# A change to a kernel

A Trainium2 kernel in Tile. Each change is traced through the code before it is run; then its result is given, and at the end why.

## The inputs

From the reference program:

~~~python
kernel_name = 'mk_decoder_preln_d1_seqx_r4_682b52'
~~~

The reference program's inputs, by name, type and shape:

~~~text
x: float32 [8, 512, 256]
ctx_1024: float32 [8, 64, 256]
mask_BxSxS2_if1: int32 [8, 512, 64]
L0_attn_w_qkv: float32 [768, 256]
L0_attn_w_out: float32 [256, 256]
L0_xattn_Wq: float32 [256, 256]
L0_xattn_bq: float32 [256]
L0_xattn_Wk: float32 [256, 256]
L0_xattn_bk: float32 [256]
L0_xattn_Wv: float32 [256, 256]
L0_xattn_bv: float32 [256]
L0_xattn_Wo: float32 [256, 256]
L0_xattn_bo: float32 [256]
L0_ffn_Wqkv: float32 [768, 256]
L0_ffn_bqkv: float32 [768]
L0_ffn_Wo: float32 [256, 256]
L0_ffn_bo: float32 [256]
L0_ffn_g1: float32 [256]
L0_ffn_be1: float32 [256]
L0_ffn_g2: float32 [256]
L0_ffn_be2: float32 [256]
L0_ffn_Wg: float32 [8, 256]
L0_ffn_W1: float32 [8, 256, 1024]
L0_ffn_b1: float32 [8, 1024]
L0_ffn_W2: float32 [8, 1024, 256]
L0_ffn_b2: float32 [8, 256]
~~~

## The kernel

This version passes the check below.

~~~python
from contextlib import ExitStack
import concourse.bass as bass
import concourse.tile as tile
from concourse import mybir
from concourse._compat import with_exitstack
F32 = mybir.dt.float32
I32 = mybir.dt.int32
AF = mybir.ActivationFunctionType
ALU = mybir.AluOpType
AX = mybir.AxisListType
PSUM = bass.MemoryType.PSUM
B, S, D = 8, 512, 256
P = 128
NC = S // P
H, HD = 16, 16
NKC = 64
PRE = 16
FH, FHD = 4, 64
E, DF = 8, 1024
NFC = DF // P
GP = P // B
NG = 4
NBLK = S // (GP * NG)
EPS = 1e-5
NEG = -1e30
C_ID, C_PREV, C_PREV1, C_BM, C_FM, C_REP, C_REV, C_MISC = (0, 128, 384, 640, 768, 896, 1024, 1032)
C_N = 1036
@with_exitstack
def decoder_kernel(ctx: ExitStack, tc: tile.TileContext, a: dict, out: bass.AP):
    nc = tc.nc
    dram = ctx.enter_context(tc.tile_pool(name="dram", bufs=1, space=bass.MemoryType.DRAM))
    const = ctx.enter_context(tc.tile_pool(name="const", bufs=1))
    small = ctx.enter_context(tc.tile_pool(name="small", bufs=4))
    ps_a = ctx.enter_context(tc.tile_pool(name="ps_a", bufs=4, space=PSUM))
    ps_t = ctx.enter_context(tc.tile_pool(name="ps_t", bufs=2, space=PSUM))
    ps_m = ctx.enter_context(tc.tile_pool(name="ps_m", bufs=2, space=PSUM))
    x2d = dram.tile([B, S, D], F32, name="x2d")
    cst = const.tile([P, C_N], F32, name="cst")
    nc.sync.dma_start(cst, a["consts"])
    ident = cst[:, C_ID : C_ID + P]
    blk = cst[:, C_BM : C_BM + P]
    mask_e = cst[:, C_MISC : C_MISC + 1]
    mask_o = cst[:, C_MISC + 1 : C_MISC + 2]
    nhalf = const.tile([P, NG], F32, name="nhalf")
    nc.gpsimd.memset(nhalf, -0.5)
    def row_bcast(pool, name):
        t = pool.tile([P, D], F32, name="bc_" + name)
        nc.sync.dma_start(t, a[name].partition_broadcast(P))
        return t
    def col(pool, ap, n, name):
        t = pool.tile([P, n], F32, name="col_" + name)
        nc.sync.dma_start(t, ap.rearrange("(c p) -> p c", p=P), allow_slow_non_contiguous=True)
        return t
    def weights(pool, name):
        n = a[name].shape[1]
        t = pool.tile([P, 2, n], F32, name="w_" + name)
        nc.sync.dma_start(t, a[name].rearrange("(k p) o -> p k o", p=P))
        return t
    def layernorm(dst, src):
        st = small.tile([P, NG, 6], F32, tag="st")
        mv = small.tile([P, NG, 2], F32, tag="mv")
        rs = small.tile([P, NG], F32, tag="rs")
        for i in range(NG):
            nc.vector.bn_stats(st[:, i, :], src[:, i, :])
            nc.vector.bn_aggr(mv[:, i, :], st[:, i, :])
        nc.vector.tensor_scalar(rs, mv[:, :, 1], EPS, None, ALU.add)
        nc.gpsimd.tensor_tensor(rs, rs, nhalf, ALU.pow)
        for i in range(NG):
            nc.vector.tensor_scalar(
                dst[:, i, :], src[:, i, :], mv[:, i, 0:1], rs[:, i : i + 1], ALU.subtract, ALU.mult
            )
    def transposed(dst, src):
        for hf in range(2):
            ps = ps_t.tile([P, NG, P], F32, tag="tr")
            for i in range(NG):
                nc.tensor.transpose(ps[:, i, :], src[:, i, hf * P : (hf + 1) * P], ident)
            if hf == 0:
                nc.vector.tensor_copy(dst[:, hf, :], ps.rearrange("p i t -> p (i t)"))
            else:
                nc.scalar.copy(dst[:, hf, :], ps.rearrange("p i t -> p (i t)"))
    def project(w, o0, xT):
        ps = ps_a.tile([P, 512], F32, tag="a")
        for k in range(2):
            nc.tensor.matmul(ps, w[:, k, o0 : o0 + P], xT[:, k, :], start=k == 0, stop=k == 1)
        return ps
    def project_rows(ps, w, o0, xT, t0):
        for k in range(2):
            nc.tensor.matmul(
                ps, xT[:, k, t0 : t0 + P], w[:, k, o0 : o0 + D], start=k == 0, stop=k == 1
            )
    w1p = ctx.enter_context(tc.tile_pool(name="w1p", bufs=1))
    with ExitStack() as p1:
        wp = p1.enter_context(tc.tile_pool(name="wp1", bufs=1))
        act = p1.enter_context(tc.tile_pool(name="act", bufs=1))
        act2 = p1.enter_context(tc.tile_pool(name="act2", bufs=2))
        sp = p1.enter_context(tc.tile_pool(name="sp", bufs=2))
        ptp = p1.enter_context(tc.tile_pool(name="ptp", bufs=4))
        tmp = p1.enter_context(tc.tile_pool(name="tmp", bufs=4))
        def load_x(b):
            xb = act2.tile([P, NC, D], F32, tag="xb", name=f"xb{b}")
            nc.sync.dma_start(xb, a["x"][b].rearrange("(c p) d -> p c d", p=P))
            return xb
        x_next = load_x(0)
        wqkv = weights(wp, "wqkv")
        wout = weights(wp, "wout")
        ctxT = wp.tile([P, 2, B * NKC], F32, name="ctxT")
        nc.sync.dma_start(ctxT, a["ctxT"].rearrange("(k p) t -> p k t", p=P))
        xwk = weights(wp, "xwk")
        xwv = weights(wp, "xwv")
        xwq = weights(wp, "xwq")
        xwo = weights(wp, "xwo")
        xbk = col(wp, a["xbk"], 2, "xbk")
        xbq = col(wp, a["xbq"], 2, "xbq")
        xbv = row_bcast(wp, "xbv")
        xbo = row_bcast(wp, "xbo")
        w1 = w1p.tile([P, E, 2, DF], F32, name="w1")
        for e in range(E):
            nc.gpsimd.dma_start(w1[:, e], a["W1"][e].rearrange("(k p) f -> p k f", p=P))
        kc = wp.tile([P, 2, B * NKC], F32, name="kc")
        for hf in range(2):
            ps = project(xwk, hf * P, ctxT)
            nc.vector.tensor_scalar(kc[:, hf, :], ps, xbk[:, hf : hf + 1], None, ALU.add)
        vc = wp.tile([P, B, H // 2, 2 * HD], F32, name="vc")
        nc.gpsimd.memset(vc, 0.0)
        for b in range(B):
            ps = ps_m.tile([P, 512], F32, tag="m")
            for r in range(2):
                for k in range(2):
                    nc.tensor.matmul(
                        ps[r * 64 : (r + 1) * 64, :D],
                        ctxT[:, k, b * NKC : (b + 1) * NKC],
                        xwv[:, k, :],
                        start=k == 0,
                        stop=k == 1,
                    )
            for r in range(2):
                rows = slice(r * 64, (r + 1) * 64)
                nc.vector.tensor_tensor(
                    vc[rows, b, :, r * HD : (r + 1) * HD],
                    ps[rows, :D].rearrange("p (j d) -> p j d", d=2 * HD)[:, :, r * HD : (r + 1) * HD],
                    xbv[rows].rearrange("p (j d) -> p j d", d=2 * HD)[:, :, r * HD : (r + 1) * HD],
                    ALU.add,
                )
        def self_attention(b, xb):
            xn = act.tile([P, NC, D], F32, tag="xn", name=f"xn{b}")
            layernorm(xn, xb)
            xT = act.tile([P, 2, S], F32, tag="xT", name=f"xT{b}")
            transposed(xT, xn)
            qe = act.tile([P, 2, S], F32, tag="qe", name=f"qe{b}")
            qo = act.tile([P, 2, S], F32, tag="qo", name=f"qo{b}")
            kT = act.tile([P, 2, S], F32, tag="kT", name=f"kT{b}")
            v = act.tile([P, NC, D], F32, tag="v", name=f"v{b}")
            for hf in range(2):
                ps = project(wqkv, hf * P, xT)
                nc.vector.tensor_scalar(qe[:, hf, :], ps, mask_e, 0.25, ALU.mult, ALU.mult)
                nc.vector.tensor_scalar(qo[:, hf, :], ps, mask_o, 0.25, ALU.mult, ALU.mult)
                ps = project(wqkv, D + hf * P, xT)
                nc.scalar.copy(kT[:, hf, :], ps)
            for c2 in range(NC // 2):
                ps = ps_m.tile([P, 2, D], F32, tag="m")
                for i in range(2):
                    project_rows(ps[:, i, :], wqkv, 2 * D, xT, (2 * c2 + i) * P)
                nc.scalar.copy(v[:, 2 * c2 : 2 * c2 + 2, :], ps)
            kg = act.tile([P, 2, P], F32, tag="kg", name=f"kg{b}")
            vg = act.tile([P, 2, P], F32, tag="vg", name=f"vg{b}")
            ps = ps_m.tile([P, 2, P], F32, tag="m")
            for hf in range(2):
                nc.tensor.matmul(
                    ps[:, hf, :],
                    cst[:PRE, C_REP : C_REP + P],
                    v[:PRE, 0, hf * P : (hf + 1) * P],
                    start=True,
                    stop=True,
                )
                nc.vector.tensor_tensor(
                    kg[:, hf, :].rearrange("p (h k) -> p h k", k=PRE),
                    kT[:, hf, :PRE].unsqueeze(1).to_broadcast([P, 8, PRE]),
                    blk.rearrange("p (h k) -> p h k", k=PRE),
                    ALU.mult,
                )
            nc.vector.tensor_tensor(
                vg, ps, blk.unsqueeze(1).to_broadcast([P, 2, P]), ALU.mult
            )
            oT = act.tile([P, 2, S], F32, tag="oT", name=f"oT{b}")
            for c in range(NC):
                for hf in range(2):
                    self_heads(b, c, hf, qe, qo, kT, v, kg, vg, oT)
            for c2 in range(NC // 2):
                ps = ps_m.tile([P, 2, D], F32, tag="m")
                for i in range(2):
                    project_rows(ps[:, i, :], wout, 0, oT, (2 * c2 + i) * P)
                sl = xb[:, 2 * c2 : 2 * c2 + 2, :]
                nc.vector.tensor_tensor(sl, ps, sl, ALU.add)
        def self_heads(b, c, hf, qe, qo, kT, v, kg, vg, oT):
            q0 = c * P
            nk = P if c == 0 else 2 * P
            k0 = q0 + P - nk
            nall = nk + (PRE if c >= 2 else 0)
            m0 = C_PREV1 if c == 1 else C_PREV
            bias = cst[:, m0 + 2 * P - nk : m0 + 2 * P]
            s = sp.tile([P, 8, 2 * P + PRE], F32, tag="s")
            for j in range(4):
                rows = slice(32 * j, 32 * j + 32)
                ps = ps_a.tile([P, 2, nk], F32, tag="a")
                for r, q in enumerate((qe, qo)):
                    nc.tensor.matmul(
                        ps[:, r, :],
                        q[rows, hf, q0 : q0 + P],
                        kT[rows, hf, k0 : k0 + nk],
                        start=True,
                        stop=True,
                    )
                nc.vector.tensor_tensor(
                    s[:, 2 * j : 2 * j + 2, :nk],
                    ps,
                    bias.unsqueeze(1).to_broadcast([P, 2, nk]),
                    ALU.add,
                )
            if c >= 2:
                ps = ps_m.tile([P, 8, PRE], F32, tag="m")
                psf = ps.rearrange("p h k -> p (h k)")
                for r, q in enumerate((qe, qo)):
                    nc.tensor.matmul(
                        psf, q[:, hf, q0 : q0 + P], kg[:, hf, :], start=r == 0, stop=r == 1
                    )
                nc.scalar.copy(s[:, :, nk:nall], ps)
            nm = tmp.tile([P, 8], F32, tag="nm")
            nc.vector.tensor_reduce(nm, s[:, :, :nall], AX.X, ALU.max, negate=True)
            sm = tmp.tile([P, 8], F32, tag="sm")
            for h in range(8):
                nc.scalar.activation(
                    s[:, h, :nall],
                    s[:, h, :nall],
                    AF.Exp,
                    bias=nm[:, h : h + 1],
                    accum_out=sm[:, h : h + 1],
                )
            rc = tmp.tile([P, 8], F32, tag="rc")
            nc.vector.reciprocal(rc, sm)
            rx = tmp.tile([P, 8, HD], F32, tag="rx")
            nc.gpsimd.tensor_copy(rx, rc.unsqueeze(2).to_broadcast([P, 8, HD]))
            nb = nk // P
            pts = []
            for j in range(4):
                pt = ps_t.tile([P, 2, nb, P], F32, tag="tr")
                for r in range(2):
                    for i in range(nb):
                        nc.tensor.transpose(
                            pt[:, r, i, :], s[:, 2 * j + r, i * P : (i + 1) * P], ident
                        )
                pT = ptp.tile([P, 2, nb, P], F32, tag="pT")
                if j % 2 == 0:
                    nc.vector.tensor_copy(pT, pt)
                else:
                    nc.scalar.copy(pT, pt)
                pts.append(pT)
            av = [ps_m.tile([P, P], F32, tag="m", name=f"av{r}") for r in range(2)]
            if c >= 2:
                pg = ps_t.tile([P, P], F32, tag="tr")
                sg = tmp.tile([P, 8, PRE], F32, tag="sg")
                nc.gpsimd.tensor_copy(sg, s[:, :, nk:nall])
                nc.tensor.transpose(pg, sg.rearrange("p h k -> p (h k)"), ident)
                pgT = tmp.tile([P, P], F32, tag="pgT")
                nc.scalar.copy(pgT, pg)
                for r in range(2):
                    nc.tensor.matmul(av[r], vg[:, hf, :], pgT, start=True, stop=False)
            for r in range(2):
                for i in range(nb):
                    for j in range(4):
                        cols = hf * P + 32 * j
                        nc.tensor.matmul(
                            av[r][32 * j : 32 * j + 32, :],
                            v[:, k0 // P + i, cols : cols + 32],
                            pts[j][:, r, i, :],
                            start=c < 2 and i == 0,
                            stop=i == nb - 1,
                        )
            rT = ps_t.tile([P, P], F32, tag="tr")
            nc.tensor.matmul(rT, rx.rearrange("p h d -> p (h d)"), ident, start=True, stop=True)
            t = tmp.tile([P, P], F32, tag="t")
            nc.scalar.activation(t, av[1], AF.Copy, scale=mask_o)
            nc.vector.scalar_tensor_tensor(t, av[0], mask_e, t, ALU.mult, ALU.add)
            nc.vector.tensor_tensor(oT[:, hf, q0 : q0 + P], rT, t, ALU.mult)
        def context_attention(b, xb):
            xn = act.tile([P, NC, D], F32, tag="xn", name=f"yn{b}")
            layernorm(xn, xb)
            xT = act.tile([P, 2, S], F32, tag="xT", name=f"yT{b}")
            transposed(xT, xn)
            nc.gpsimd.tensor_tensor(xb, xb, xbo.unsqueeze(1).to_broadcast([P, NC, D]), ALU.add)
            qe = act.tile([P, 2, S], F32, tag="qe", name=f"xqe{b}")
            qo = act.tile([P, 2, S], F32, tag="qo", name=f"xqo{b}")
            qT = act.tile([P, 2, S], F32, tag="kT", name=f"xqT{b}")
            for hf in range(2):
                ps = project(xwq, hf * P, xT)
                nc.vector.tensor_scalar(
                    qT[:, hf, :], ps, xbq[:, hf : hf + 1], 0.25, ALU.add, ALU.mult
                )
                nc.gpsimd.tensor_scalar(qe[:, hf, :], qT[:, hf, :], mask_e, None, ALU.mult)
                nc.gpsimd.tensor_scalar(qo[:, hf, :], qT[:, hf, :], mask_o, None, ALU.mult)
            mi = act.tile([P, NC, NKC], I32, tag="mi", name=f"mi{b}")
            nc.sync.dma_start(mi, a["mask"][b].rearrange("(c p) k -> p c k", p=P))
            mk = act.tile([P, NC, NKC], F32, tag="mk", name=f"mk{b}")
            nc.vector.tensor_scalar(mk, mi, 0.0, None, ALU.not_equal)
            mb = act.tile([P, NC, NKC], F32, tag="mb", name=f"mb{b}")
            nc.vector.tensor_scalar(mb, mk, -1.0, 1e9, ALU.add, ALU.mult)
            oT = act.tile([P, 2, S], F32, tag="oT", name=f"xoT{b}")
            for c in range(NC):
                q0 = c * P
                s = sp.tile([P, H, NKC], F32, tag="s")
                s5 = s.rearrange("p (f j r) k -> p f j r k", f=2, j=4)
                for j in range(4):
                    rows = slice(32 * j, 32 * j + 32)
                    ps = ps_a.tile([P, 2, 2, NKC], F32, tag="a")
                    for hf in range(2):
                        for r, q in enumerate((qe, qo)):
                            nc.tensor.matmul(
                                ps[:, hf, r, :],
                                q[rows, hf, q0 : q0 + P],
                                kc[rows, hf, b * NKC : (b + 1) * NKC],
                                start=True,
                                stop=True,
                            )
                    for hf in range(2):
                        nc.vector.tensor_tensor(
                            s5[:, hf, j],
                            ps[:, hf],
                            mk[:, c, :].unsqueeze(1).to_broadcast([P, 2, NKC]),
                            ALU.mult,
                        )
                nc.gpsimd.tensor_tensor(
                    s, s, mb[:, c, :].unsqueeze(1).to_broadcast([P, H, NKC]), ALU.add
                )
                mx = tmp.tile([P, H], F32, tag="mx")
                nc.vector.tensor_reduce(mx, s, AX.X, ALU.max)
                nc.gpsimd.tensor_tensor(
                    s, s, mx.unsqueeze(2).to_broadcast([P, H, NKC]), ALU.subtract
                )
                nc.scalar.activation(s, s, AF.Exp)
                sm = tmp.tile([P, H], F32, tag="xsm")
                nc.vector.tensor_reduce(sm, s, AX.X, ALU.add)
                nc.vector.reciprocal(sm, sm)
                nc.gpsimd.tensor_tensor(
                    s, s, sm.unsqueeze(2).to_broadcast([P, H, NKC]), ALU.mult
                )
                av = ps_m.tile([P, 2, P], F32, tag="m")
                for hf in range(2):
                    pt = ps_t.tile([P, 4, P], F32, tag="tr")
                    for j in range(4):
                        h = hf * 8 + 2 * j
                        nc.tensor.transpose(
                            pt[:, j, :], s[:, h : h + 2, :].rearrange("p r k -> p (r k)"), ident
                        )
                    pT = ptp.tile([P, 4, P], F32, tag="pT")
                    if hf == 0:
                        nc.vector.tensor_copy(pT, pt)
                    else:
                        nc.scalar.copy(pT, pt)
                    for j in range(4):
                        nc.tensor.matmul(
                            av[32 * j : 32 * j + 32, hf, :],
                            vc[:, b, hf * 4 + j, :],
                            pT[:, j, :],
                            start=True,
                            stop=True,
                        )
                nc.scalar.copy(oT[:, :, q0 : q0 + P], av)
            for c2 in range(NC // 2):
                ps = ps_m.tile([P, 2, D], F32, tag="m")
                for i in range(2):
                    project_rows(ps[:, i, :], xwo, 0, oT, (2 * c2 + i) * P)
                sl = xb[:, 2 * c2 : 2 * c2 + 2, :]
                nc.vector.tensor_tensor(sl, ps, sl, ALU.add)
        for b in range(B):
            xb = x_next
            if b + 1 < B:
                x_next = load_x(b + 1)
            self_attention(b, xb)
            context_attention(b, xb)
            nc.sync.dma_start(x2d[b].rearrange("(c p) d -> p c d", p=P), xb)
    wp = ctx.enter_context(tc.tile_pool(name="wp2", bufs=1))
    fwqkv = weights(wp, "fwqkv")
    fwo = weights(wp, "fwo")
    fbqkv = col(wp, a["fbqkv"][: 2 * D], 4, "fbqkv")
    fbv = wp.tile([P, D], F32, name="fbv")
    nc.sync.dma_start(fbv, a["fbqkv"][2 * D :].partition_broadcast(P))
    fbo = row_bcast(wp, "fbo")
    g1, be1, g2, be2 = (row_bcast(wp, n) for n in ("g1", "be1", "g2", "be2"))
    wg = weights(wp, "wg")
    b1 = wp.tile([P, E, NFC], F32, name="b1")
    nc.sync.dma_start(b1, a["b1"].rearrange("e (c p) -> p e c", p=P), allow_slow_non_contiguous=True)
    b2 = wp.tile([E, D], F32, name="b2")
    nc.sync.dma_start(b2, a["b2"])
    w2 = wp.tile([P, E, NFC, D], F32, name="w2")
    for e in range(E):
        nc.gpsimd.dma_start(w2[:, e], a["W2"][e].rearrange("(c p) d -> p c d", p=P))
    fx = ctx.enter_context(tc.tile_pool(name="fx", bufs=2))
    fs = ctx.enter_context(tc.tile_pool(name="fs", bufs=2))
    fh = ctx.enter_context(tc.tile_pool(name="fh", bufs=10))
    def over_tiles(row):
        return row.unsqueeze(1).to_broadcast([P, NG, D])
    for n in range(NBLK):
        x2 = fx.tile([P, NG, D], F32, tag="x2", name=f"x2_{n}")
        for g in range(NG):
            p0 = (n * NG + g) * GP
            nc.sync.dma_start(x2[:, g, :], x2d[:, p0 : p0 + GP, :])
        y = fx.tile([P, NG, D], F32, tag="y", name=f"y_{n}")
        layernorm(y, x2)
        xT = fx.tile([P, 2, 512], F32, tag="xT", name=f"fxT_{n}")
        transposed(xT, y)
        nc.gpsimd.tensor_tensor(y, y, over_tiles(fbo), ALU.add)
        qT, kT = [], []
        for hf in range(2):
            ps = project(fwqkv, hf * P, xT)
            t = fh.tile([P, 512], F32, tag="h")
            nc.vector.tensor_scalar(t, ps, fbqkv[:, hf : hf + 1], 0.125, ALU.add, ALU.mult)
            qT.append(t)
            ps = project(fwqkv, D + hf * P, xT)
            t = fh.tile([P, 512], F32, tag="h")
            nc.scalar.activation(t, ps, AF.Identity, bias=fbqkv[:, 2 + hf : 3 + hf])
            kT.append(t)
        vs = []
        for gg in range(NG // 2):
            ps = ps_m.tile([P, 2, D], F32, tag="m")
            for i in range(2):
                project_rows(ps[:, i, :], fwqkv, 2 * D, xT, (2 * gg + i) * P)
            t = fh.tile([P, 2, D], F32, tag="h")
            nc.vector.tensor_tensor(t, ps, fbv.unsqueeze(1).to_broadcast([P, 2, D]), ALU.add)
            vs.append(t)
        for g in range(NG):
            t0 = g * P
            s = fs.tile([P, FH, P], F32, tag="s")
            s4 = s.rearrange("p (f r) t -> p f r t", r=2)
            for r in range(2):
                rows = slice(64 * r, 64 * r + 64)
                ps = ps_a.tile([P, 2, P], F32, tag="a")
                for hf in range(2):
                    nc.tensor.matmul(
                        ps[:, hf, :],
                        qT[hf][rows, t0 : t0 + P],
                        kT[hf][rows, t0 : t0 + P],
                        start=True,
                        stop=True,
                    )
                nc.vector.tensor_tensor(
                    s4[:, :, r, :],
                    ps,
                    cst[:, C_FM : C_FM + P].unsqueeze(1).to_broadcast([P, 2, P]),
                    ALU.add,
                )
            nm = small.tile([P, FH], F32, tag="fnm")
            nc.vector.tensor_reduce(nm, s, AX.X, ALU.max, negate=True)
            sm = small.tile([P, FH], F32, tag="fsm")
            for h in range(FH):
                nc.scalar.activation(
                    s[:, h, :], s[:, h, :], AF.Exp, bias=nm[:, h : h + 1], accum_out=sm[:, h : h + 1]
                )
            nc.vector.reciprocal(sm, sm)
            nc.gpsimd.tensor_tensor(s, s, sm.unsqueeze(2).to_broadcast([P, FH, P]), ALU.mult)
            pt = ps_t.tile([P, FH, P], F32, tag="tr")
            for h in range(FH):
                nc.tensor.transpose(pt[:, h, :], s[:, h, :], ident)
            pT = fs.tile([P, FH, P], F32, tag="pT")
            nc.scalar.copy(pT, pt)
            av = ps_m.tile([P, 2, P], F32, tag="m")
            for h in range(FH):
                hf, r = divmod(h, 2)
                nc.tensor.matmul(
                    av[64 * r : 64 * r + 64, hf, :],
                    vs[g // 2][:, g % 2, h * FHD : (h + 1) * FHD],
                    pT[:, h, :],
                    start=True,
                    stop=True,
                )
            oT = fs.tile([P, 2, P], F32, tag="oT")
            nc.vector.tensor_copy(oT, av)
            ps = ps_m.tile([P, D], F32, tag="m")
            project_rows(ps, fwo, 0, oT, 0)
            nc.vector.tensor_tensor(y[:, g, :], ps, y[:, g, :], ALU.add)
        layernorm(y, y)
        nc.gpsimd.tensor_tensor(y, y, over_tiles(g1), ALU.mult)
        nc.gpsimd.tensor_tensor(y, y, over_tiles(be1), ALU.add)
        yT = fx.tile([P, 2, 512], F32, tag="xT", name=f"fyT_{n}")
        transposed(yT, y)
        ps = ps_m.tile([P, NG, E], F32, tag="m")
        for g in range(NG):
            for k in range(2):
                nc.tensor.matmul(
                    ps[:, g, :], yT[:, k, g * P : (g + 1) * P], wg[:, k, :], start=k == 0, stop=k == 1
                )
        lg = small.tile([P, NG, E], F32, tag="lg")
        nc.vector.tensor_copy(lg, ps)
        top = small.tile([P, NG], F32, tag="top")
        mk = small.tile([P, NG, E], F32, tag="emk")
        for i in range(2):
            nc.vector.tensor_reduce(top, lg, AX.X, ALU.max)
            nc.vector.tensor_tensor(
                mk, lg, top.unsqueeze(2).to_broadcast([P, NG, E]), ALU.is_equal
            )
            if i == 0:
                rev = cst[:, C_REV : C_REV + E].unsqueeze(1).to_broadcast([P, NG, E])
                nc.vector.tensor_tensor(lg, mk, rev, ALU.mult)
        pm = ps_t.tile([E, NG, P], F32, tag="tr")
        for g in range(NG):
            nc.tensor.transpose(pm[:, g, :], mk[:, g, :], ident)
        mT = fh.tile([E, NG, P], F32, tag="h")
        nc.scalar.copy(mT, pm)
        for gg in range(NG // 2):
            ps = ps_m.tile([P, 2, D], F32, tag="m")
            for i in range(2):
                nc.tensor.matmul(ps[:, i, :], mT[:, 2 * gg + i, :], b2, start=True, stop=True)
            sl = y[:, 2 * gg : 2 * gg + 2, :]
            nc.vector.tensor_tensor(sl, ps, sl, ALU.add)
        for e in range(E):
            hs = []
            for f in range(NFC):
                ps = ps_a.tile([P, 512], F32, tag="a")
                for k in range(2):
                    nc.tensor.matmul(
                        ps, w1[:, e, k, f * P : (f + 1) * P], yT[:, k, :], start=k == 0, stop=k == 1
                    )
                h = fh.tile([P, 512], F32, tag="h")
                if f % 2 == 0:
                    nc.scalar.activation(h, ps, AF.Relu, bias=b1[:, e, f : f + 1])
                else:
                    nc.vector.tensor_scalar(h, ps, b1[:, e, f : f + 1], 0.0, ALU.add, ALU.max)
                hs.append(h)
            for g in range(NG):
                ps = ps_m.tile([P, D], F32, tag="m")
                for f in range(NFC):
                    nc.tensor.matmul(
                        ps,
                        hs[f][:, g * P : (g + 1) * P],
                        w2[:, e, f, :],
                        start=f == 0,
                        stop=f == NFC - 1,
                    )
                nc.vector.scalar_tensor_tensor(
                    y[:, g, :], ps, mk[:, g, e : e + 1], y[:, g, :], ALU.mult, ALU.add
                )
        layernorm(y, y)
        nc.gpsimd.tensor_tensor(y, y, over_tiles(g2), ALU.mult)
        nc.gpsimd.tensor_tensor(x2, x2, over_tiles(be2), ALU.add)
        nc.vector.tensor_tensor(y, y, x2, ALU.add)
        for g in range(NG):
            p0 = (n * NG + g) * GP
            nc.sync.dma_start(out[:, p0 : p0 + GP, :], y[:, g, :])
def _constants():
    import numpy as np
    i = np.arange(P)
    c = np.zeros((P, C_N), np.float32)
    c[:, C_ID : C_ID + P] = np.eye(P)
    far = np.float32(NEG)
    cur = np.where(i[None, :] <= i[:, None], 0, far)
    prev = np.where(i[None, :] > i[:, None], 0, far)
    prev1 = np.where((i[None, :] > i[:, None]) | (i[None, :] < PRE), 0, far)
    c[:, C_PREV : C_PREV + 2 * P] = np.concatenate([prev, cur], 1)
    c[:, C_PREV1 : C_PREV1 + 2 * P] = np.concatenate([prev1, cur], 1)
    c[:, C_BM : C_BM + P] = i[:, None] // HD == i[None, :] // HD
    c[:, C_FM : C_FM + P] = np.where(i[:, None] % GP == i[None, :] % GP, 0, far)
    c[:PRE, C_REP : C_REP + P] = i[:PRE, None] == i[None, :] % PRE
    c[:, C_REV : C_REV + E] = np.arange(E, 0, -1)
    c[:, C_MISC] = i // HD % 2 == 0
    c[:, C_MISC + 1] = i // HD % 2 == 1
    return c
def build(nc, arrays):
    args = {
        name: nc.dram_tensor(f"in_{name}", v.shape, mybir.dt.from_np(v.dtype), kind="ExternalInput").ap()
        for name, v in arrays.items()
    }
    out = nc.dram_tensor("out_0", (B, S, D), F32, kind="ExternalOutput").ap()
    with tile.TileContext(nc) as tc:
        decoder_kernel(tc, args, out)
def layout(i):
    import numpy as np
    def t(name):
        return np.ascontiguousarray(np.asarray(i[name]).T)
    def v(name):
        return np.ascontiguousarray(np.asarray(i[name]))
    return {
        "consts": _constants(),
        "x": v("x"),
        "mask": v("mask_BxSxS2_if1"),
        "ctxT": np.ascontiguousarray(v("ctx_1024").reshape(B * NKC, D).T),
        "wqkv": t("L0_attn_w_qkv"),
        "wout": t("L0_attn_w_out"),
        "xwq": t("L0_xattn_Wq"),
        "xbq": v("L0_xattn_bq"),
        "xwk": t("L0_xattn_Wk"),
        "xbk": v("L0_xattn_bk"),
        "xwv": t("L0_xattn_Wv"),
        "xbv": v("L0_xattn_bv"),
        "xwo": t("L0_xattn_Wo"),
        "xbo": v("L0_xattn_bo"),
        "fwqkv": t("L0_ffn_Wqkv"),
        "fbqkv": v("L0_ffn_bqkv"),
        "fwo": t("L0_ffn_Wo"),
        "fbo": v("L0_ffn_bo"),
        "g1": v("L0_ffn_g1"),
        "be1": v("L0_ffn_be1"),
        "g2": v("L0_ffn_g2"),
        "be2": v("L0_ffn_be2"),
        "wg": t("L0_ffn_Wg"),
        "W1": v("L0_ffn_W1"),
        "b1": v("L0_ffn_b1"),
        "W2": v("L0_ffn_W2"),
        "b2": v("L0_ffn_b2"),
    }
def kernel(**inputs):
    import concourse.bacc as bacc
    from concourse.bass_utils import run_bass_kernel_spmd
    arrays = layout(inputs)
    nc = bacc.Bacc("TRN2", target_bir_lowering=False, num_devices=1)
    build(nc, arrays)
    r = run_bass_kernel_spmd(nc, [{f"in_{k}": v for k, v in arrays.items()}], core_ids=[0])
    return r.results[0]["out_0"]
~~~

## The check

Each version is built for the chip and then run in the instruction-level simulator with its race detector on. The run must end, and the outputs must be finite and agree with the reference within bounds. A version can fail by a data race, a semaphore race, a deadlock, NaN or inf, wrong values, a read of memory that it has not written, or a refusal by the build. The simulator fills memory that was never written with NaN and refuses most reads of bytes that still belong to an earlier tile. Tile gives a tile its slot at its first write; tiles of one tag take their slots in the order in which the code first writes them, while other ready work may be reordered; a deadlock over slots is found when the kernel is built.

## Change 1, to the kernel above

~~~diff
--- before.py
+++ after.py
@@ -23,8 +23,13 @@
 NBLK = S // (GP * NG)
 EPS = 1e-5
 NEG = -1e30
+NGRP = S // GP
+NT = (B * S + E * (P - 1)) // P
+ROW = 2 * D + 1
+FAR = 1 << 20
 C_ID, C_PREV, C_PREV1, C_BM, C_FM, C_REP, C_REV, C_MISC = (0, 128, 384, 640, 768, 896, 1024, 1032)
-C_N = 1036
+C_LT, C_TOK, C_POS, C_TILE, C_128, C_SCAN, C_E4 = (1036, 1164, 1196, 1236, 1276, 1308, 1372)
+C_N = 1380
 @with_exitstack
 def decoder_kernel(ctx: ExitStack, tc: tile.TileContext, a: dict, out: bass.AP):
     nc = tc.nc
@@ -35,6 +40,7 @@
     ps_t = ctx.enter_context(tc.tile_pool(name="ps_t", bufs=2, space=PSUM))
     ps_m = ctx.enter_context(tc.tile_pool(name="ps_m", bufs=2, space=PSUM))
     x2d = dram.tile([B, S, D], F32, name="x2d")
+    rows_d = dram.tile([E * B * S, ROW], I32, name="rows_d")
     cst = const.tile([P, C_N], F32, name="cst")
     nc.sync.dma_start(cst, a["consts"])
     ident = cst[:, C_ID : C_ID + P]
@@ -88,7 +94,6 @@
             nc.tensor.matmul(
                 ps, xT[:, k, t0 : t0 + P], w[:, k, o0 : o0 + D], start=k == 0, stop=k == 1
             )
-    w1p = ctx.enter_context(tc.tile_pool(name="w1p", bufs=1))
     with ExitStack() as p1:
         wp = p1.enter_context(tc.tile_pool(name="wp1", bufs=1))
         act = p1.enter_context(tc.tile_pool(name="act", bufs=1))
@@ -113,9 +118,6 @@
         xbq = col(wp, a["xbq"], 2, "xbq")
         xbv = row_bcast(wp, "xbv")
         xbo = row_bcast(wp, "xbo")
-        w1 = w1p.tile([P, E, 2, DF], F32, name="w1")
-        for e in range(E):
-            nc.gpsimd.dma_start(w1[:, e], a["W1"][e].rearrange("(k p) f -> p k f", p=P))
         kc = wp.tile([P, 2, B * NKC], F32, name="kc")
         for hf in range(2):
             ps = project(xwk, hf * P, ctxT)
@@ -386,16 +388,22 @@
     fbo = row_bcast(wp, "fbo")
     g1, be1, g2, be2 = (row_bcast(wp, n) for n in ("g1", "be1", "g2", "be2"))
     wg = weights(wp, "wg")
-    b1 = wp.tile([P, E, NFC], F32, name="b1")
-    nc.sync.dma_start(b1, a["b1"].rearrange("e (c p) -> p e c", p=P), allow_slow_non_contiguous=True)
-    b2 = wp.tile([E, D], F32, name="b2")
-    nc.sync.dma_start(b2, a["b2"])
     w2 = wp.tile([P, E, NFC, D], F32, name="w2")
     for e in range(E):
         nc.gpsimd.dma_start(w2[:, e], a["W2"][e].rearrange("(c p) d -> p c d", p=P))
     fx = ctx.enter_context(tc.tile_pool(name="fx", bufs=2))
     fs = ctx.enter_context(tc.tile_pool(name="fs", bufs=2))
     fh = ctx.enter_context(tc.tile_pool(name="fh", bufs=10))
+    ws = ctx.enter_context(tc.tile_pool(name="ws", bufs=3))
+    mo = ctx.enter_context(tc.tile_pool(name="mo", bufs=2))
+    tb = []
+    for i in range(3):
+        tb.append(wp.tile([P, ROW], F32, name=f"tb{i}"))
+        nc.gpsimd.memset(tb[i], 0.0)
+    ones = wp.tile([P, P], F32, name="ones")
+    nc.gpsimd.memset(ones, 1.0)
+    seen = wp.tile([P, E], F32, name="seen0")
+    nc.gpsimd.memset(seen, 0.0)
     def over_tiles(row):
         return row.unsqueeze(1).to_broadcast([P, NG, D])
     for n in range(NBLK):
@@ -403,7 +411,8 @@
         for g in range(NG):
             p0 = (n * NG + g) * GP
             nc.sync.dma_start(x2[:, g, :], x2d[:, p0 : p0 + GP, :])
-        y = fx.tile([P, NG, D], F32, tag="y", name=f"y_{n}")
+        yr = fx.tile([P, NG, ROW], F32, tag="y", name=f"y_{n}")
+        y = yr[:, :, :D]
         layernorm(y, x2)
         xT = fx.tile([P, 2, 512], F32, tag="xT", name=f"fxT_{n}")
         transposed(xT, y)
@@ -479,6 +488,10 @@
         layernorm(y, y)
         nc.gpsimd.tensor_tensor(y, y, over_tiles(g1), ALU.mult)
         nc.gpsimd.tensor_tensor(y, y, over_tiles(be1), ALU.add)
+        nc.gpsimd.tensor_tensor(yr[:, :, D : 2 * D], x2, over_tiles(be2), ALU.add)
+        nc.vector.tensor_copy(
+            yr[:, :, 2 * D], cst[:, C_TOK + n * NG : C_TOK + (n + 1) * NG]
+        )
         yT = fx.tile([P, 2, 512], F32, tag="xT", name=f"fyT_{n}")
         transposed(yT, y)
         ps = ps_m.tile([P, NG, E], F32, tag="m")
@@ -499,51 +512,156 @@
             if i == 0:
                 rev = cst[:, C_REV : C_REV + E].unsqueeze(1).to_broadcast([P, NG, E])
                 nc.vector.tensor_tensor(lg, mk, rev, ALU.mult)
-        pm = ps_t.tile([E, NG, P], F32, tag="tr")
+        pr = ps_t.tile([P, NG, E], F32, tag="tr")
         for g in range(NG):
-            nc.tensor.transpose(pm[:, g, :], mk[:, g, :], ident)
-        mT = fh.tile([E, NG, P], F32, tag="h")
-        nc.scalar.copy(mT, pm)
-        for gg in range(NG // 2):
-            ps = ps_m.tile([P, 2, D], F32, tag="m")
-            for i in range(2):
-                nc.tensor.matmul(ps[:, i, :], mT[:, 2 * gg + i, :], b2, start=True, stop=True)
-            sl = y[:, 2 * gg : 2 * gg + 2, :]
-            nc.vector.tensor_tensor(sl, ps, sl, ALU.add)
-        for e in range(E):
-            hs = []
-            for f in range(NFC):
-                ps = ps_a.tile([P, 512], F32, tag="a")
+            nc.tensor.matmul(
+                pr[:, g, :], cst[:, C_LT : C_LT + P], mk[:, g, :], start=True, stop=False
+            )
+            nc.tensor.matmul(pr[:, g, :], ones, seen, start=False, stop=True)
+            nseen = small.tile([P, E], F32, tag="seen", name=f"seen{n}_{g}")
+            nc.vector.tensor_tensor(nseen, seen, mk[:, g, :], ALU.add)
+            seen = nseen
+        rk = small.tile([P, NG, E], F32, tag="rk")
+        nc.vector.tensor_tensor(
+            rk, pr, cst[:, C_E4 : C_E4 + E].unsqueeze(1).to_broadcast([P, NG, E]), ALU.add
+        )
+        nc.vector.tensor_tensor(rk, rk, mk, ALU.mult)
+        slot = small.tile([P, NG], F32, tag="slot")
+        nc.vector.tensor_reduce(slot, rk, AX.X, ALU.add)
+        sloti = small.tile([P, NG], I32, tag="sloti")
+        nc.vector.tensor_copy(sloti, slot)
+        for g in range(NG):
+            nc.gpsimd.indirect_dma_start(
+                out=rows_d,
+                out_offset=bass.IndirectOffsetOnAxis(ap=sloti[:, g : g + 1], axis=0),
+                in_=yr[:, g, :].bitcast(I32),
+                in_offset=None,
+            )
+    pn = ps_t.tile([P, E], F32, tag="tr")
+    nc.tensor.matmul(pn, ones, seen, start=True, stop=True)
+    cnt = wp.tile([P, E], F32, name="cnt")
+    nc.vector.tensor_copy(cnt, pn)
+    def by_pairs(n, m, name):
+        return wp.tile([P, n, m], F32, name=name)
+    t8 = by_pairs(E, NGRP, "t8")
+    nc.vector.tensor_tensor(
+        t8,
+        cnt.unsqueeze(2).to_broadcast([P, E, NGRP]),
+        cst[:, C_128 : C_128 + NGRP].unsqueeze(1).to_broadcast([P, E, NGRP]),
+        ALU.is_gt,
+    )
+    nt = wp.tile([P, E], F32, name="nt")
+    nc.vector.tensor_reduce(nt, t8, AX.X, ALU.add)
+    sc = by_pairs(E, E, "sc")
+    nc.vector.tensor_tensor(
+        sc,
+        nt.unsqueeze(1).to_broadcast([P, E, E]),
+        cst[:, C_SCAN : C_SCAN + E * E].rearrange("p (a b) -> p a b", b=E),
+        ALU.mult,
+    )
+    first = wp.tile([P, E], F32, name="first")
+    nc.vector.tensor_reduce(first, sc, AX.X, ALU.add)
+    last = wp.tile([P, E], F32, name="last")
+    nc.vector.tensor_tensor(last, first, nt, ALU.add)
+    tiles = cst[:, C_TILE : C_TILE + NT].unsqueeze(2).to_broadcast([P, NT, E])
+    own = by_pairs(NT, E, "own")
+    nc.vector.tensor_tensor(own, tiles, first.unsqueeze(1).to_broadcast([P, NT, E]), ALU.is_ge)
+    past = by_pairs(NT, E, "past")
+    nc.vector.tensor_tensor(past, tiles, last.unsqueeze(1).to_broadcast([P, NT, E]), ALU.is_ge)
+    ei = wp.tile([P, NT], F32, name="ei")
+    nc.vector.tensor_reduce(ei, past, AX.X, ALU.add)
+    nc.vector.tensor_scalar(ei, ei, float(E - 1), None, ALU.min)
+    eidx = wp.tile([P, NT], I32, name="eidx")
+    nc.vector.tensor_copy(eidx, ei)
+    nc.vector.tensor_tensor(own, own, past, ALU.subtract)
+    off = wp.tile([P, E], F32, name="off")
+    nc.vector.scalar_tensor_tensor(
+        off, first, -float(P), cst[:, C_E4 : C_E4 + E], ALU.mult, ALU.add
+    )
+    end = wp.tile([P, E], F32, name="end")
+    nc.vector.scalar_tensor_tensor(end, first, float(P), cnt, ALU.mult, ALU.add)
+    pos = cst[:, C_POS : C_POS + NT]
+    tmp8 = by_pairs(NT, E, "tmp8")
+    nc.vector.tensor_tensor(tmp8, own, end.unsqueeze(1).to_broadcast([P, NT, E]), ALU.mult)
+    void = wp.tile([P, NT], F32, name="void")
+    nc.vector.tensor_reduce(void, tmp8, AX.X, ALU.add)
+    nc.vector.tensor_tensor(void, pos, void, ALU.is_ge)
+    nc.vector.tensor_scalar(void, void, float(FAR), None, ALU.mult)
+    nc.vector.tensor_tensor(tmp8, own, off.unsqueeze(1).to_broadcast([P, NT, E]), ALU.mult)
+    src = wp.tile([P, NT], F32, name="src")
+    nc.vector.tensor_reduce(src, tmp8, AX.X, ALU.add)
+    nc.vector.tensor_tensor(src, src, pos, ALU.add)
+    nc.vector.tensor_tensor(src, src, void, ALU.add)
+    srci = wp.tile([P, NT], I32, name="srci")
+    nc.vector.tensor_copy(srci, src)
+    for i in range(NT):
+        e_sp = nc.sync.value_load(eidx[0:1, i : i + 1], min_val=0, max_val=E - 1)
+        e_pe = nc.tensor.value_load(eidx[0:1, i : i + 1], min_val=0, max_val=E - 1)
+        w1 = ws.tile([P, 2, DF], F32, tag="w1", name=f"w1_{i}")
+        nc.sync.dma_start(w1, a["W1"][bass.ds(e_sp, 1)].rearrange("o (k p) f -> p (o k) f", p=P))
+        b1 = ws.tile([P, NFC], F32, tag="b1", name=f"b1_{i}")
+        nc.sync.dma_start(b1, a["b1"][bass.ds(e_sp, 1)].rearrange("o p c -> p (o c)"))
+        b2 = ws.tile([P, D], F32, tag="b2", name=f"b2_{i}")
+        nc.sync.dma_start(
+            b2, a["b2"][bass.ds(e_sp, 1)].to_broadcast([P, D])
+        )
+        t = tb[i % len(tb)]
+        nc.gpsimd.indirect_dma_start(
+            out=t.bitcast(I32),
+            out_offset=None,
+            in_=rows_d,
+            in_offset=bass.IndirectOffsetOnAxis(ap=srci[:, i : i + 1], axis=0),
+            bounds_check=E * B * S - 1,
+            oob_is_err=False,
+        )
+        to = small.tile([P, 1], I32, tag="to")
+        nc.vector.tensor_tensor(to, t[:, 2 * D : 2 * D + 1], void[:, i : i + 1], ALU.add)
+        pt = ps_t.tile([P, 2, P], F32, tag="tr")
+        for k in range(2):
+            nc.tensor.transpose(pt[:, k, :], t[:, k * P : (k + 1) * P], ident)
+        tT = mo.tile([P, 2, P], F32, tag="tT")
+        nc.vector.tensor_copy(tT, pt)
+        h = mo.tile([P, NFC, P], F32, tag="h")
+        for f4 in range(2):
+            ps = ps_a.tile([P, 4, P], F32, tag="a")
+            for j in range(4):
+                f = f4 * 4 + j
                 for k in range(2):
                     nc.tensor.matmul(
-                        ps, w1[:, e, k, f * P : (f + 1) * P], yT[:, k, :], start=k == 0, stop=k == 1
+                        ps[:, j, :], w1[:, k, f * P : (f + 1) * P], tT[:, k, :], start=k == 0, stop=k == 1
                     )
-                h = fh.tile([P, 512], F32, tag="h")
-                if f % 2 == 0:
-                    nc.scalar.activation(h, ps, AF.Relu, bias=b1[:, e, f : f + 1])
+            for j in range(4):
+                f = f4 * 4 + j
+                if f4 == 0:
+                    nc.scalar.activation(h[:, f, :], ps[:, j, :], AF.Relu, bias=b1[:, f : f + 1])
                 else:
-                    nc.vector.tensor_scalar(h, ps, b1[:, e, f : f + 1], 0.0, ALU.add, ALU.max)
-                hs.append(h)
-            for g in range(NG):
-                ps = ps_m.tile([P, D], F32, tag="m")
-                for f in range(NFC):
-                    nc.tensor.matmul(
-                        ps,
-                        hs[f][:, g * P : (g + 1) * P],
-                        w2[:, e, f, :],
-                        start=f == 0,
-                        stop=f == NFC - 1,
-                    )
-                nc.vector.scalar_tensor_tensor(
-                    y[:, g, :], ps, mk[:, g, e : e + 1], y[:, g, :], ALU.mult, ALU.add
-                )
-        layernorm(y, y)
-        nc.gpsimd.tensor_tensor(y, y, over_tiles(g2), ALU.mult)
-        nc.gpsimd.tensor_tensor(x2, x2, over_tiles(be2), ALU.add)
-        nc.vector.tensor_tensor(y, y, x2, ALU.add)
-        for g in range(NG):
-            p0 = (n * NG + g) * GP
-            nc.sync.dma_start(out[:, p0 : p0 + GP, :], y[:, g, :])
+                    nc.vector.tensor_scalar(h[:, f, :], ps[:, j, :], b1[:, f : f + 1], 0.0, ALU.add, ALU.max)
+        ps = ps_m.tile([P, D], F32, tag="m")
+        for f in range(NFC):
+            nc.tensor.matmul(
+                ps, h[:, f, :], w2[:, bass.ds(e_pe, 1), f, :].rearrange("p o d -> p (o d)"), start=f == 0, stop=f == NFC - 1
+            )
+        r = mo.tile([P, D], F32, tag="r")
+        nc.gpsimd.tensor_tensor(r, t[:, :D], b2, ALU.add)
+        nc.vector.tensor_tensor(r, ps, r, ALU.add)
+        st = small.tile([P, 6], F32, tag="st1")
+        mv = small.tile([P, 2], F32, tag="mv1")
+        nc.vector.bn_stats(st, r)
+        nc.vector.bn_aggr(mv, st)
+        rs = small.tile([P, 1], F32, tag="rs1")
+        nc.vector.tensor_scalar(rs, mv[:, 1:2], EPS, None, ALU.add)
+        nc.gpsimd.tensor_tensor(rs, rs, nhalf[:, :1], ALU.pow)
+        nc.vector.tensor_scalar(r, r, mv[:, 0:1], rs, ALU.subtract, ALU.mult)
+        nc.gpsimd.tensor_tensor(r, r, g2, ALU.mult)
+        nc.vector.tensor_tensor(r, r, t[:, D : 2 * D], ALU.add)
+        nc.gpsimd.indirect_dma_start(
+            out=out.rearrange("b s d -> (b s) d"),
+            out_offset=bass.IndirectOffsetOnAxis(ap=to, axis=0),
+            in_=r,
+            in_offset=None,
+            bounds_check=B * S - 1,
+            oob_is_err=False,
+        )
 def _constants():
     import numpy as np
     i = np.arange(P)
@@ -559,6 +677,13 @@
     c[:, C_FM : C_FM + P] = np.where(i[:, None] % GP == i[None, :] % GP, 0, far)
     c[:PRE, C_REP : C_REP + P] = i[:PRE, None] == i[None, :] % PRE
     c[:, C_REV : C_REV + E] = np.arange(E, 0, -1)
+    c[:, C_LT : C_LT + P] = i[:, None] < i[None, :]
+    c[:, C_TOK : C_TOK + NGRP] = (i // GP * S + i % GP)[:, None] + GP * np.arange(NGRP)
+    c[:, C_POS : C_POS + NT] = i[:, None] + P * np.arange(NT)
+    c[:, C_TILE : C_TILE + NT] = np.arange(NT)
+    c[:, C_128 : C_128 + NGRP] = P * np.arange(NGRP)
+    c[:, C_SCAN : C_SCAN + E * E] = (np.arange(E)[None, :] < np.arange(E)[:, None]).reshape(-1)
+    c[:, C_E4 : C_E4 + E] = B * S * np.arange(E)
     c[:, C_MISC] = i // HD % 2 == 0
     c[:, C_MISC + 1] = i // HD % 2 == 1
     return c
@@ -601,7 +726,7 @@
         "be2": v("L0_ffn_be2"),
         "wg": t("L0_ffn_Wg"),
         "W1": v("L0_ffn_W1"),
-        "b1": v("L0_ffn_b1"),
+        "b1": np.ascontiguousarray(v("L0_ffn_b1").reshape(E, NFC, P).transpose(0, 2, 1)),
         "W2": v("L0_ffn_W2"),
         "b2": v("L0_ffn_b2"),
     }
~~~

### Trace

1. Hunks in order.
- Constants: `NT` = (4096 + 1016)//128 = 39, `NGRP` = 32, `ROW` = 513, `FAR` = 2^20, new `cst` columns up to `C_N` = 1380.
- DRAM tile `rows_d` [32768, 513] I32.
- `w1p` and the resident `w1` load are removed.
- Resident `b1` and `b2` are removed. New: pools `ws` (bufs 3) and `mo` (bufs 2), `tb0..2`, `ones`, `seen0`.
- Tag "y" widens to `yr` [P, 4, 513]; columns 256..511 take x2+be2 and column 512 takes the token id.
- The dense experts give way to ranking (`pr` on "tr", tag "seen"), a scatter into `rows_d`, tile tables, and a 39-trip loop of `value_load`, dynamic DMAs, gather, MLP and scatter to `out`.
- The host fills the new constants and lays `b1` out as [E, P, NFC].

2. Constant columns. C_LT 1036..1164, C_TOK +32 = 1196, C_POS 39 wide to 1235, C_TILE 1236..1275, C_128 1276..1308, C_SCAN +64 = 1372, C_E4 +8 = 1380. No ranges overlap. Token id for partition p = 16b + s in group j is b·512 + s + 16j, which matches the load `x2d[:, p0 : p0 + GP, :]`.

3. SBUF in phase 2, bytes per partition.
- const: 5520 + 16, about 5.5 KiB.
- wp2: fwqkv 6144, fwo 2048, six broadcast rows 6144, w2 65536, tb 3×2052, ones 512, t8 1024, sc 256, own/past/tmp8 3×1248, small tables about 1.2 KiB. About 91 KiB.
- fx: 2×(4096 + 8208 + 4096), 32 KiB. fs: 2×5120, 10 KiB. fh: 20 KiB.
- ws: 3×(8192 + 32 + 1024), 27 KiB. mo: 2×(1024 + 4096 + 1024), 12 KiB. small: about 4 KiB.
The total is near 202 KiB. The Trainium skill, "SBUF — State Buffer", gives about 208 KiB usable, so about 6 KiB remain. The 64 KiB of `w1` has gone, and the sum fits. PSUM keeps 4+2+2 = 8 banks; `ps` [P,4,P] is 2048 bytes, one bank.

4. Does the two-matmul group on `pr` lose bits? For g = 0, `start=True` writes columns 0..7, and `ones, seen, start=False` adds onto them. For g = 1, `start=True` clears the bank's bits only after group 0 has closed. By the Trainium skill, "PSUM — Partial Sum Buffer", that clears bits and not data, and matmuls complete in program order. The earlier columns stay readable for `rk`. The same holds for `ps[:, j, :]` with k = 0, 1.

5. Can the tag "seen" (bufs 4) deadlock? `seen0_3` takes the fourth slot. `seen1_0` reads `seen0_3` and needs the slot of `seen0_0`. The readers of `seen0_0` are the g = 1 matmul and the add making `seen0_1`, both earlier in the code. At most two are live at once. The last tile, `seen7_3`, is read by `pn`. On "tr", `pr` is released by `rk`, whose inputs need no further "tr" slot. No cycle forms.

6. Rank values. `C_LT[k, m]` = k < m as lhsT counts earlier partitions with the same expert, and `ones @ seen` sums the per-partition counts of all earlier groups. `mk` is one-hot after the `rev` pass. So slot = 4096e + rank, unique and below 32768. The scatter's indices are unique, and its source `yr[:, g, :]` is fully written: columns 0..255 by layernorm, 256..511 and 512 by the two new writes.

7. Tile tables, with counts of 512 each. nt = #{j: 512 > 128j} = 4, first = 4e, last = 4e + 4.
- Tile 0: own = expert 0, off = 0, src = p.
- Tile 17: `past` sums to 4, off = 16384 − 2048, pos = 2176 + p, src = 16512 + p, which is rank 128 + p of expert 4.
- Tile 38: own is all zero, end sum 0, void = FAR, ei clipped to 7.
With cnt = 500, end = 128·first + 500, so ranks 500..511 are void. Every in-bounds src names a row written by the scatter, and sum of nt ≤ 39 covers every token. All values stay under 2^24.

8. Do void rows carry NaN? With `oob_is_err=False` and src ≥ FAR, the indices exceed `bounds_check`. Rows skipped by the gather keep what `tb` held: the `memset(tb[i], 0.0)` on trips 0..2, older finite tokens later. The variance plus EPS is positive, so the pow is finite. `to` = stale id + FAR exceeds 4095, so the scatter drops such rows. The gather views `rows_d` whole while most rows are unwritten; it is I32 and only indexed rows move. How the simulator checks the unindexed rows is not shown in the printed lines.

9. Reuse of `tb`. Trip 3 gathers into `tb0` after trip 0 read it in `to`, the transposes and two adds. It is one named tile, so Tile's dependency tracking puts the write after those reads. The gathers read `rows_d` after 32 scatters to the same pool tile; the wait comes from that tile's history, not from queue order.

10. DMA ordering at the outputs. The Trainium skill, "DMA: Bandwidth & Descriptors", says DMAs on one queue are not ordered. The 39 scatters each name all of `out` but write disjoint rows, since each token has one slot. The `rows_d` scatters are disjoint in the same way. No byte is written twice, though a detector working on whole access patterns depends on Tile's edges, which are not printed.

11. Operands. The PSUM readers are VectorE and ScalarE with one PSUM input each; GpSimd's `r, t[:, :D], b2` are all SBUF. Within one `ps` only one engine evacuates, chosen by `f4`. The dynamic `w2` slice is the moving operand, N = 256, with its register loaded on TensorE; the DMA register is loaded on SP. `to` converts an fp32 sum to I32, exact below 2^24. `yr` rows step 2052 bytes, fp32 aligned. `eidx` is written once, before any `value_load`. The loop holds 39 loads per engine; the Trainium skill does not say how many registers an engine has, so a refusal for registers or for a register-offset operand stays open.

12. Arithmetic. The old form was LN(y + b2[e] + MLP_e(y))·g2 + x2 + be2. The new `r` = ps + (t[:, :D] + b2), normalised, times g2, plus `t[:, D : 2 * D]`, which is the same. `b1[p, f]` = b1[e, 128f + p] matches the partition of hidden chunk f. The removed `out` stores are replaced row for row.

13. Weighing. No certain fault appears in the printed lines. The open risks, in the order met, are a build refusal (registers, dynamic operand, thin SBUF margin), then a simulator complaint about the gather or the scatters. The riskiest new access is the gather from partly written `rows_d` into `tb`. It is closed by `src + void` with `bounds_check=E * B * S - 1`, and by `nc.gpsimd.memset(tb[i], 0.0)`. The forecast is a pass, with moderate confidence.

Verdict before the run: it passes the check (chance of passing: 57 in 100).

### Result

The version passed the check. It also gave the right result on a Trainium2 chip.

## Why change 1 passed

A near version read memory that it had not written, or went out of bounds:

~~~text
RuntimeError: Attempt to read data for sbuf tensor y_0_8981 (id: 1102) accessed memory that's potentially conflicting with
  - rx_8236 (line 242, id: 1009)
~~~

From that version to this one:

~~~diff
--- before.py
+++ after.py
@@ -26,5 +26,5 @@
 NGRP = S // GP
 NT = (B * S + E * (P - 1)) // P
-ROW = 2 * D + 2
+ROW = 2 * D + 1
 FAR = 1 << 20
 C_ID, C_PREV, C_PREV1, C_BM, C_FM, C_REP, C_REV, C_MISC = (0, 128, 384, 640, 768, 896, 1024, 1032)
@@ -41,5 +41,5 @@
     ps_m = ctx.enter_context(tc.tile_pool(name="ps_m", bufs=2, space=PSUM))
     x2d = dram.tile([B, S, D], F32, name="x2d")
-    rows_d = dram.tile([E * B * S, ROW], F32, name="rows_d")
+    rows_d = dram.tile([E * B * S, ROW], I32, name="rows_d")
     cst = const.tile([P, C_N], F32, name="cst")
     nc.sync.dma_start(cst, a["consts"])
@@ -535,5 +535,5 @@
                 out=rows_d,
                 out_offset=bass.IndirectOffsetOnAxis(ap=sloti[:, g : g + 1], axis=0),
-                in_=yr[:, g, :],
+                in_=yr[:, g, :].bitcast(I32),
                 in_offset=None,
             )
@@ -608,5 +608,5 @@
         t = tb[i % len(tb)]
         nc.gpsimd.indirect_dma_start(
-            out=t,
+            out=t.bitcast(I32),
             out_offset=None,
             in_=rows_d,
~~~

The weakest place is the scatter into `rows_d`, which reads the whole row `yr[:, g, :]`. The rule comes from the check's statement and the message: most reads of bytes that the tile has not written, and that still belong to an earlier tile, are refused. With `ROW = 2 * D + 1` the row has 513 columns and each has a writer: 0..255 from `layernorm(y, x2)`, 256..511 from the add into `yr[:, :, D : 2 * D]`, and 512 from the copy into `yr[:, :, 2 * D]`.

The near version had `ROW = 2 * D + 2`, 514 columns, and no line wrote column 513. The other lines that differ only change the view of the moved rows from F32 to I32, and they give column 513 no writer. The message names `y_0_8981`, the `yr` of block n = 0, in conflict with `rx_8236`, a tile of the phase-1 pool `tmp`, whose bytes were freed when that pool closed. The reading instruction is not named; it is likely the first scatter, as it is the only read of a full `yr` row. The earlier kernel was safe because `y` was [P, NG, D] and layernorm wrote all of it.

After the scatter only the gather would move column 513, into `tb`, and no compute line uses it, so the chip's result would likely be unharmed (not run).

The trace in hindsight. Step 6 decided it: it listed a writer for every column of `yr[:, g, :]`, 0..255, 256..511 and 512. Step 13 ranked the gather from `rows_d` as the riskiest access, while the near version failed on the scatter's source. Steps 8 and 10 rested on simulator and Tile behaviour that is not printed, and step 11 left registers open. The result settles these: the build accepted 39 `value_load`s per engine, the register-offset `w2` operand and the SBUF total, and the simulator accepted the gather and the scatters. The chip run separately gave the right result.

To carry over. When a tile is widened into a packed row and a DMA reads the whole row, count the row's columns and name a writer for each one before that DMA, padding included.
